# Layer-0 passage reworked: scores from the turned residual with centred weights, norm from the variance, new tick schedule

A Trainium2 kernel in raw Bass, reviewed for correctness before it was run.

## The reference

~~~python
import numpy as np
import jax
import jax.numpy as jnp
def _softmax(x, axis=-1):
    return jax.nn.softmax(x, axis=axis)
def _gelu(x):
    return jax.nn.gelu(x, approximate=True)
def _silu(x):
    return jax.nn.silu(x)
def _sigmoid(x):
    return jax.nn.sigmoid(x)
def _layernorm(x, axis=-1, eps=1e-5):
    m = jnp.mean(x, axis=axis, keepdims=True)
    v = jnp.var(x, axis=axis, keepdims=True)
    return (x - m) / jnp.sqrt(v + eps)
def _scatter_add(tgt, idx, src, axis=0):
    return tgt.at[idx].add(src)
def _segment_sum(src, seg, n):
    return jax.ops.segment_sum(src, seg, n)
kernel_name = 'mk_adj_resnorm_d2_adj_128_c4228a'
def setup_inputs(seed: int = 0):
    np.random.seed(seed)
    _w = jnp.asarray
    def _rec_inputs():
        import jax
        import jax.numpy as jnp
        _gk = jax.random.key(seed)
        x = -0.000929 + 1 * jax.random.normal(jax.random.fold_in(_gk, 1), (8192, 128), jnp.float32)
        _w = (1.0 + jnp.arange(8192, dtype=jnp.float32)) ** -0.5
        _w = _w / _w.mean()
        _pij = jnp.clip(0.000976562 * _w[:, None] * _w[None, :], 0.0, 1.0)
        _a = jax.random.uniform(jax.random.fold_in(_gk, 2), (8192, 8192)) < _pij
        _a = jnp.logical_or(_a, jnp.eye(8192, dtype=bool))
        _af = _a.astype(jnp.float32)
        _af = _af * jax.random.uniform(jax.random.fold_in(_gk, 3), (8192, 8192), jnp.float32, 0.05, 1)
        adj = _af
        return x, adj
    x, adj = _rec_inputs()
    def _L0_gnn_setup():
        import jax, jax.numpy as jnp
        import numpy as np
        N = 8192
        H = 128
        key = jax.random.key(seed)
        k_x, k_A, k_W = jax.random.split(key, 3)
        x = jax.random.normal(k_x, (N, H), dtype=jnp.float32)
        A = jax.random.uniform(k_A, (N, N), dtype=jnp.float32)
        alpha = jnp.array([0.5], dtype=jnp.float32)
        bound = 1.0 / np.sqrt(H)
        W = jax.random.uniform(k_W, (H, H), dtype=jnp.float32, minval=-bound, maxval=bound)
        b = jnp.zeros((H,), dtype=jnp.float32)
        t = jnp.zeros((1,), dtype=jnp.float32)
        return {'t': t, 'x': x, 'A': A, 'alpha': alpha, 'W': W, 'b': b}
    _L0_gnn_all = _L0_gnn_setup()
    _L0_gnn_in = {k: v for k, v in _L0_gnn_all.items() if k in ('t', 'alpha', 'W', 'b', )}
    del _L0_gnn_all
    def _L1_gnn_setup():
        import jax, jax.numpy as jnp
        import numpy as np
        MIN_NORM = 1e-15
        PROJ_EPS = 1e-05
        C = 1.0
        def artanh(x):
            x = jnp.clip(x, -1.0 + 1e-07, 1.0 - 1e-07)
            return 0.5 * (jnp.log1p(x) - jnp.log1p(-x))
        def logmap0(p, c):
            sqrt_c = c ** 0.5
            norm = jnp.maximum(jnp.linalg.norm(p, axis=-1, keepdims=True), MIN_NORM)
            return p * (artanh(sqrt_c * norm) / (sqrt_c * norm))
        def expmap0(u, c):
            sqrt_c = c ** 0.5
            norm = jnp.maximum(jnp.linalg.norm(u, axis=-1, keepdims=True), MIN_NORM)
            return jnp.tanh(sqrt_c * norm) * u / (sqrt_c * norm)
        def proj(x, c):
            norm = jnp.maximum(jnp.linalg.norm(x, axis=-1, keepdims=True), MIN_NORM)
            maxnorm = (1.0 - PROJ_EPS) / c ** 0.5
            return jnp.where(norm > maxnorm, x / norm * maxnorm, x)
        def dense_att(x, adj, w, b):
            d = x.shape[-1]
            s_left = x @ w[:d]
            s_right = x @ w[d:]
            score = jax.nn.sigmoid(s_left[:, None] + s_right[None, :] + b[0])
            return adj * score
        key = jax.random.key(seed)
        k1, k2, k3, k4 = jax.random.split(key, 4)
        n, d = (8192, 128)
        x = jax.random.normal(k1, (n, d), jnp.float32) * 0.01
        adj = (jax.random.uniform(k2, (n, n), jnp.float32) < 0.005).astype(jnp.float32)
        std = 1.0 / np.sqrt(2 * d)
        w_par = jax.random.normal(k3, (2 * d,), jnp.float32) * std
        w_chi = jax.random.normal(k4, (2 * d,), jnp.float32) * std
        b_par = jnp.zeros((1,), jnp.float32)
        b_chi = jnp.zeros((1,), jnp.float32)
        return {'x': x, 'adj': adj, 'w_par': w_par, 'b_par': b_par, 'w_chi': w_chi, 'b_chi': b_chi}
    _L1_gnn_all = _L1_gnn_setup()
    _L1_gnn_in = {k: v for k, v in _L1_gnn_all.items() if k in ('w_par', 'b_par', 'w_chi', 'b_chi', )}
    del _L1_gnn_all
    return {
        "x": x,
        "adj": adj,
        "L0_gnn_t": _L0_gnn_in["t"],
        "L0_gnn_alpha": _L0_gnn_in["alpha"],
        "L0_gnn_W": _L0_gnn_in["W"],
        "L0_gnn_b": _L0_gnn_in["b"],
        "L1_gnn_w_par": _L1_gnn_in["w_par"],
        "L1_gnn_b_par": _L1_gnn_in["b_par"],
        "L1_gnn_w_chi": _L1_gnn_in["w_chi"],
        "L1_gnn_b_chi": _L1_gnn_in["b_chi"],
    }
def reference(x, adj, L0_gnn_t, L0_gnn_alpha, L0_gnn_W, L0_gnn_b, L1_gnn_w_par, L1_gnn_b_par, L1_gnn_w_chi, L1_gnn_b_chi):
    import jax
    import jax.numpy as jnp
    def _L0_gnn_ref(t, x, A, alpha, W, b):
        import jax, jax.numpy as jnp
        import numpy as np
        N = 8192
        H = 128
        a = alpha[0]
        A_prime = a * A
        diag = jnp.diagonal(A_prime) + (1.0 - a)
        A_prime = A_prime.at[jnp.arange(N), jnp.arange(N)].set(diag)
        out_degree = A_prime.sum(axis=1)
        inv_deg = jnp.where(out_degree == 0.0, 0.0, 1.0 / out_degree)
        x = inv_deg[:, None] * A_prime @ x
        x = x @ W.T + b
        return jax.nn.relu(x)
    def _L1_gnn_ref(x, adj, w_par, b_par, w_chi, b_chi):
        import jax, jax.numpy as jnp
        import numpy as np
        MIN_NORM = 1e-15
        PROJ_EPS = 1e-05
        C = 1.0
        def artanh(x):
            x = jnp.clip(x, -1.0 + 1e-07, 1.0 - 1e-07)
            return 0.5 * (jnp.log1p(x) - jnp.log1p(-x))
        def logmap0(p, c):
            sqrt_c = c ** 0.5
            norm = jnp.maximum(jnp.linalg.norm(p, axis=-1, keepdims=True), MIN_NORM)
            return p * (artanh(sqrt_c * norm) / (sqrt_c * norm))
        def expmap0(u, c):
            sqrt_c = c ** 0.5
            norm = jnp.maximum(jnp.linalg.norm(u, axis=-1, keepdims=True), MIN_NORM)
            return jnp.tanh(sqrt_c * norm) * u / (sqrt_c * norm)
        def proj(x, c):
            norm = jnp.maximum(jnp.linalg.norm(x, axis=-1, keepdims=True), MIN_NORM)
            maxnorm = (1.0 - PROJ_EPS) / c ** 0.5
            return jnp.where(norm > maxnorm, x / norm * maxnorm, x)
        def dense_att(x, adj, w, b):
            d = x.shape[-1]
            s_left = x @ w[:d]
            s_right = x @ w[d:]
            score = jax.nn.sigmoid(s_left[:, None] + s_right[None, :] + b[0])
            return adj * score
        x_tangent = logmap0(x, C)
        adj_att_par = dense_att(x_tangent, adj, w_par, b_par)
        adj_att_chi = dense_att(x_tangent, adj.T, w_chi, b_chi)
        support_t = adj_att_chi @ x_tangent + adj_att_par @ x_tangent
        return proj(expmap0(support_t, C), C)
    x = _layernorm(x + _L0_gnn_ref(L0_gnn_t, x, adj, L0_gnn_alpha, L0_gnn_W, L0_gnn_b), axis=-1)
    x = _layernorm(x + _L1_gnn_ref(x, adj, L1_gnn_w_par, L1_gnn_b_par, L1_gnn_w_chi, L1_gnn_b_chi), axis=-1)
    return x
_drawn_inputs = setup_inputs
def setup_inputs(seed=0):
    import zlib
    import numpy as np
    out = dict(_drawn_inputs(seed))
    spreads = {'L0_gnn_b': (0.0, 0.1)}
    factors = {'L1_gnn_w_par': 3.801, 'L1_gnn_w_chi': 4.306}
    for name, (base, spread) in spreads.items():
        noise = np.random.default_rng([zlib.crc32(name.encode()), seed]).standard_normal(out[name].shape)
        drawn = base * np.exp(spread * noise) if base else spread * noise
        out[name] = jnp.asarray(drawn.astype(out[name].dtype))
    for name, factor in factors.items():
        out[name] = (out[name] * factor).astype(out[name].dtype)
    return out
~~~

## The kernel before

This version passed the check below.

Parts that the change does not touch are left out, as marked.

~~~python
from contextlib import ExitStack
import concourse.bass as bass
from concourse import mybir
F32 = mybir.dt.float32
ALU = mybir.AluOpType
ACT = mybir.ActivationFunctionType
N = 8192
P = 128
D = 128
BP = 1024
NPAN = N // BP
TPP = BP // P
BANK = 512
GC = 512
GT = GC // P
NG = N // GC
TURNED = 0
LN_EPS = 1e-5
MIN_NORM = 1e-15
CLIP = 1.0 - 1e-7
MAXNORM = 1.0 - 1e-5
CH = 2 * BP
UPP = N // P
PPP = UPP // 2
PAIRS = NPAN * PPP
EARLY = 3
RING = 7
EXTRA = 3
CB = 3
KB = 3
SB = 3
PE_LAG = 2
(T_EVAC, T_FOLD, T_DEG, T_INV, T_LIN, T_RES, T_STATS, T_STD, T_RSTD, T_X1, T_SQ, T_NRM, T_LOGA, T_LN, T_FAC, T_XT,
 T_TURN, T_XTT, T_PRP, T_PRCR, T_ROWS, T_COPY, T_LOADL) = (0, 0, 1, 2, 4, 6, 7, 8, 9, 10, 11, 12, 13, 14, 15, 16,
                                                           18, 18, 19, 20, 22, 23, 25)
T_LOADX, T_SCALEX = 25, 29
T_UNITS = 22
T_OWN = 27
LATE_PE = {2: T_DEG, 6: T_LIN, 27: T_TURN, 31: T_PRP, 34: T_ROWS}
LATE_ACT = {14: T_STD, 17: T_X1, 19: T_SQ, 21: T_NRM, 24: T_LN, 27: T_XT, 32: T_XTT, 39: T_COPY}
LATE_DVE = {5: T_INV, 10: T_RES, 11: T_STATS, 14: T_RSTD, 21: T_LOGA, 24: T_FAC, 34: T_PRCR}
def early_groups():
    groups = []
    for a in range(NPAN - 1):
        for p in range(min(EARLY, a + 1)):
            groups.append((p, range(0 if p == a else a * TPP, (a + 1) * TPP), a))
    return groups
def plan():
    unit_at, units, ends, waiting = {}, [], [], []
    groups = early_groups()
    for k, (p, tiles, a) in enumerate(groups):
        for jt in tiles:
            waiting.append((k, p, jt, (a + 1) * PPP + (T_OWN if p == a else T_UNITS)))
    for g in range(PAIRS):
        if waiting and waiting[0][3] <= g:
# ... lines 56 to 76 left out
UNIT_AT, UNIT, N_EARLY, GROUPS, ENDS = plan()
UNITS = len(UNIT)
GROUP_START = {0: 0} | {ENDS[k - 1] + 1: k for k in range(1, len(ENDS))}
LATE0 = N_EARLY
TURN = 4
BLOCK = [n for n in range(N_EARLY, UNITS) if UNIT[n][1] >= EARLY and UNIT[n][2] // TPP == UNIT[n][1]]
OWN = [n for i, n in enumerate(BLOCK) if i % TPP < TURN]
OWN_AT = {n: i for i, n in enumerate(OWN)}
BLOCK_AT = {n: i // TPP for i, n in enumerate(BLOCK)}
# ... lines 86 to 99 left out
FINALS = finals()
FIN_OF = {p: k for k, (p, _) in enumerate(FINALS)}
F_EVAC, F_SQUARE, F_NORMS, F_NORMS_SLOT, F_ROOT, F_FLOOR, F_INV, F_RSTD, F_SHIFT, F_TANH, F_MAPPED, F_INV2, F_SCALES, \
    F_NORM, F_TURN, F_SLOT, F_ADD, F_STATS, F_AGGR = 3, 4, 4, 6, 7, 8, 9, 9, 11, 12, 13, 14, 16, 14, 16, 18, 19, 20, 28
F_EPS = 30
F_STORE = 36
L_ROOT, L_RSTD, L_SHIFT, L_NORM = 34, 36, 37, 40
F_STEPS = 9
def f_steps(k, i):
    return k * F_STEPS + i
SLOT_TWO, SLOT_THREE = LATE0, LATE0 + 41
def slot_plan():
    plans = {"unit": {}, "norms": {}, "final": {}}
    holder = {0: ("layer 0", 0), 1: ("passage", 0), 2: None}
    starts = {b + F_NORMS_SLOT: ("norms", k) for k, (_, b) in enumerate(FINALS)}
    starts |= {b + F_SLOT: ("final", k) for k, (_, b) in enumerate(FINALS)}
    uses = []
    for n in range(UNITS):
        if n in starts:
            uses.append(starts[n] + (n,))
        uses.append(("unit", n, n))
    uses += [("norms", len(FINALS) - 1, UNITS), ("final", len(FINALS) - 1, UNITS)]
    last = 2
    for kind, i, n in uses:
        if n < SLOT_TWO:
            s = 2
        elif n < SLOT_THREE:
            s = 0 if last == 2 else 2
        else:
# ... lines 129 to 131 left out
        holder[s] = (kind, i)
    return plans["unit"], plans["norms"], plans["final"]
SLOT_OF_UNIT, SLOT_OF_NORMS, SLOT_OF_FINAL = slot_plan()
ROWS_GONE = max(k for k, (p, _, a) in enumerate(GROUPS) if p == 2 and a < NPAN - 1)
# ... lines 136 to 160 left out
LOADS = load_plan()
LOAD_OF = {(kind, j): (e, c) for kind, j, e, _, c in LOADS}
# ... lines 163 to 178 left out
ROWS_OF = row_plan()
# ... lines 180 to 196 left out
EVAC_AT_PAIR, EVAC_AT_UNIT = evac_plan()
ADDED = [sum(p < EARLY and p < a < NPAN - 1 for p, _, a in GROUPS[:k]) for k in range(len(GROUPS))]
ADDED_ALL = ADDED[-1]
ROW_LOAD_AT = {}
# ... lines 201 to 203 left out
MORE = LATE0 + 16
# ... lines 205 to 209 left out
APART = {n for n in range(MORE + 8, UNITS) if n % 8 == 2 and n not in OWN_AT}
SUMS = [n + 1 - sum(m in APART for m in range(n + 1)) for n in range(UNITS)]
LAST_OF_EARLY = {ENDS[k]: k for k, (p, _, a) in enumerate(GROUPS) if p < EARLY and a == NPAN - 1}
GROUP_OF_FINAL = [max(k for k, (q, _, _) in enumerate(GROUPS) if q == p) for p, _ in FINALS]
def adj_resnorm_kernel(nc, x_g, xT, g_blk, a_blk, WT, b_row, alpha, w_par, b_par, w_chi, b_chi, out):
    with ExitStack() as ctx:
        def sb(name, shape):
            return ctx.enter_context(nc.sbuf_tensor(name, shape, F32))
        def sem(name):
            return ctx.enter_context(nc.semaphore(name))
        ring = sb("ring", [P, RING * CH])
        xA = sb("xA", [P, N])
        xtA = sb("xtA", [P, N])
        acc = sb("acc", [P, EARLY * BP])
        scores = sb("scores", [P, 3, 2, BP])
        chi_few = sb("chi", [P, CB, BP])
        keys_few = sb("keys", [P, KB, BP])
        dsum = sb("dsum", [P, 2 * BP])
        yb = sb("yb", [P, BP])
        taken = sb("taken", [P, BP])
        res = sb("res", [P, BP])
        xTt = yb
        rows = xTt[0:TPP, 0:2 * P]
        prcr = sb("prcr", [P, UPP * 2])
        ones = sb("ones", [P, 1])
        ident = sb("ident", [P, P])
        WTs = sb("WTs", [P, D])
        w4 = sb("w4", [P, 4])
        scored = sb("scored", [P, 2 * TPP])
        bpc = sb("bpc", [P, 2])
        bpc2 = sb("bpc2", [P, 2 * TPP])
        bb = sb("bb", [P, D])
        alph = sb("alph", [P, 1])
        oma = sb("oma", [P, 1])
        epsc = sb("epsc", [P, 1])
        mv = sb("mv", [P, TPP, 2])
        bst = sb("bst", [P, TPP, 6])
        small = sb("small", [P, 20, TPP])
        (std, rstd, ss, nrm, nrm2, clp, om, rom, tt2, uu, lnu, um1, zz, ums, l1p,
         dg, sf, rc, inv, mb) = [small[:, k, :] for k in range(20)]
        fs = sb("fs", [P, 12, UPP])
        mvf = sb("mvf", [P, UPP, 2])
        bstf = sb("bstf", [P, TPP, 6])
        s_n, s_nm, s_th, s_rn, s_s1, s_n2, s_s, s_sd, s_rs, s_mb, s_fac, s_e = [fs[:, k, :] for k in range(12)]
        uT = dsum[:, 0:BP]
        sqT = dsum[:, BP:2 * BP]
        x1f = [yb, res]
        def entry(e):
            if e == RING + EXTRA:
# ... lines 259 to 276 left out
        ps = [ctx.enter_context(nc.psum_tensor(f"ps{k}", [P, CH], F32)) for k in range(2)]
        slots = [ps[0][:, 0:BP], ps[0][:, BP:CH], ps[1][:, 0:BP]]
        Y, E = slots[0], slots[1]
        outp = ps[1][:, BP:CH]
        plcl_d = nc.dram_tensor("plcl_d", [2, N], F32)
        const_in = sem("const_in")
        ident_ready = sem("ident_ready")
        oma_ready = sem("oma_ready")
# ... lines 285 to 297 left out
        xTs_scaled = sem("xTs_scaled")
        y_evac = sem("y_evac")
        h_ready = sem("h_ready")
        res_ready = sem("res_ready")
        var_ready = sem("var_ready")
        std_ready = sem("std_ready")
        mb_ready = sem("mb_ready")
        x1_ready = sem("x1_ready")
        ss_ready = sem("ss_ready")
        nrm_ready = sem("nrm_ready")
        u_ready = sem("u_ready")
        ln_ready = sem("ln_ready")
        fac_ready = sem("fac_ready")
        xt_ready = sem("xt_ready")
        xTp_ready = sem("xTp_ready")
        xTt_ready = sem("xTt_ready")
        prp_ready = sem("prp_ready")
        scored_ready = sem("scored_ready")
        prcr_ready = sem("prcr_ready")
        rowp_ready = sem("rowp_ready")
        rows_ready = sem("rows_ready")
# ... lines 319 to 346 left out
        N_CONST = 9
        def slot_free(eng, before):
# ... lines 349 to 359 left out
            else:
                eng.wait_ge(rows_ready, NPAN)
                eng.wait_ge(prcr_ready, NPAN)
        block = ctx.enter_context(nc.Block())
        @block.sync
# ... lines 365 to 412 left out
                             .rearrange("p (c e) -> p c e", e=2 * D)).then_inc(out_done, 16)
            sp.wait_ge(out_done, 16 * (NPAN + 1))
        @block.gpsimd
        def _(pool):
            pool.memset(ones[:, :], 1.0).then_inc(ident_ready, 1)
            pool.memset(epsc[:, :], LN_EPS).then_inc(ident_ready, 1)
            pool.memset(ident[:, :], 0.0).then_inc(ident_ready, 1)
            pool.wait_ge(ident_ready, 3)
            pool.affine_select(out=ident[:, :], in_=ident[:, :], compare_op=ALU.not_equal, fill=1.0, base=0,
                               pattern=[[-1, P]], channel_multiplier=1).then_inc(ident_ready, 1)
            def fold(r):
                pool.wait_ge(deg_added, (r + 1) * PPP)
                pool.tensor_tensor(out=dsum[:, 0:BP], in0=dsum[:, 0:BP], in1=dsum[:, BP:2 * BP],
                                   op=ALU.add).then_inc(folded, 1)
            def second_product(n):
                t, here, count = loaded("nat", n // 2)
                pool.wait_ge(here, count)
                pool.wait_ge(c_ready, n + 1)
                pool.tensor_tensor(out=chi(n), in0=chi(n), in1=half(t, n),
                                   op=ALU.mult).then_inc(m2_ready, 1)
            def add_taken(k):
                p, _, a = GROUPS[k]
# ... lines 435 to 437 left out
                pool.wait_ge(out_evac, k + 1)
                pool.tensor_tensor(out=at, in0=taken[:, :], in1=at, op=ALU.add).then_inc(acc_added, 1)
            def norm_floor(k):
                at = slice(k * TPP, (k + 1) * TPP)
                pool.wait_ge(f_norm, k + 1)
                pool.tensor_scalar(s_nm[:, at], s_n[:, at], MIN_NORM, None, ALU.max).then_inc(f_step, 1)
            def mapped_norm(k):
                at = slice(k * TPP, (k + 1) * TPP)
                pool.wait_ge(f_step, f_steps(k, 2))
                pool.wait_ge(f_tanh, k + 1)
                pool.tensor_tensor(out=s_s1[:, at], in0=s_th[:, at], in1=s_rn[:, at], op=ALU.mult).then_inc(f_step, 1)
                pool.wait_ge(f_step, f_steps(k, 3))
                pool.tensor_tensor(out=s_n2[:, at], in0=s_s1[:, at], in1=s_n[:, at], op=ALU.mult).then_inc(f_step, 1)
                pool.wait_ge(f_step, f_steps(k, 4))
                pool.tensor_scalar(s_n2[:, at], s_n2[:, at], MIN_NORM, None, ALU.max).then_inc(f_step, 1)
                pool.tensor_tensor(out=s_s1[:, at], in0=s_s1[:, at], in1=factors(k), op=ALU.mult).then_inc(f_step, 1)
            def factors(k):
                p, _ = FINALS[k]
                return s_fac[:, p * TPP:(p + 1) * TPP]
            def epsilon(k):
                at = slice(k * TPP, (k + 1) * TPP)
                pool.tensor_tensor(out=s_e[:, at], in0=factors(k), in1=factors(k), op=ALU.mult).then_inc(e_ready, 1)
                pool.wait_ge(e_ready, 2 * k + 1)
                pool.tensor_scalar(s_e[:, at], s_e[:, at], LN_EPS, None, ALU.mult).then_inc(e_ready, 1)
            def add_epsilon(k):
                at = slice(k * TPP, (k + 1) * TPP)
                pool.wait_ge(e_ready, 2 * k + 2)
                pool.wait_ge(fvar_ready, k + 1)
                pool.tensor_tensor(out=s_e[:, at], in0=mvf[:, at, 1], in1=s_e[:, at], op=ALU.add).then_inc(ve_ready, 1)
            def scales(k):
                at = slice(k * TPP, (k + 1) * TPP)
                pool.wait_ge(f_step, f_steps(k, 7))
                pool.tensor_scalar(s_s[:, at], s_s[:, at], MAXNORM, 1.0, ALU.mult, ALU.min).then_inc(f_step, 1)
                pool.wait_ge(f_step, f_steps(k, 8))
                pool.tensor_tensor(out=s_s[:, at], in0=s_s1[:, at], in1=s_s[:, at], op=ALU.mult).then_inc(f_step, 1)
            def shift(k):
                at = slice(k * TPP, (k + 1) * TPP)
                pool.wait_ge(rs_ready, k + 1)
                pool.tensor_tensor(out=s_mb[:, at], in0=mvf[:, at, 0], in1=s_rs[:, at], op=ALU.mult).then_inc(mb_raw, 1)
                pool.wait_ge(mb_raw, k + 1)
                pool.tensor_scalar(s_mb[:, at], s_mb[:, at], -1.0, None, ALU.mult).then_inc(bias_ready, 1)
            def final(k, i):
                if i == F_FLOOR:
# ... lines 481 to 500 left out
            for n in range(N_EARLY, UNITS):
                if n == LATE0 + 2 * T_FOLD:
                    fold(NPAN - 1)
                for k, (_, b) in enumerate(FINALS):
# ... lines 505 to 516 left out
        def _(act):
            def load_xT(r):
                if r > 0:
                    act.wait_ge(h_ready, r)
                    act.wait_ge(prp_ready, r)
                    act.wait_ge(rowp_ready, r)
                    act.wait_ge(rows_out, 32 * r)
                act.dma_start(yb[:, :], xT[:, r * BP:(r + 1) * BP]).then_inc(xT_in, 16)
            def scale_xT(r):
                act.wait_ge(xT_in, 16 * (r + 1))
                act.wait_ge(oma_ready, 1)
                act.activation(yb[:, :], yb[:, :], ACT.Copy, scale=oma[:, 0:1]).then_inc(xTs_scaled, 1)
            def deviation(r):
                act.wait_ge(var_ready, r + 1)
                act.activation(std, mv[:, :, 1], ACT.Sqrt, bias=epsc[:, 0:1]).then_inc(std_ready, 1)
            def normalise(r):
                act.wait_ge(mb_ready, r + 1)
                for k in range(TPP):
                    ins = act.activation(res[:, k * D:(k + 1) * D], res[:, k * D:(k + 1) * D], ACT.Identity,
                                         bias=mb[:, k:k + 1], scale=rstd[:, k:k + 1])
                ins.then_inc(x1_ready, 1)
                act.wait_ge(x1_ready, r + 1)
            def squares(r):
                act.wait_ge(h_ready, r + 1)
                for k in range(TPP):
                    ins = act.activation(xTt[:, k * D:(k + 1) * D], res[:, k * D:(k + 1) * D], ACT.Square,
                                         accum_out=ss[:, k:k + 1])
                ins.then_inc(ss_ready, 1)
            def norms(r):
                act.wait_ge(ss_ready, r + 1)
                act.activation(nrm, ss, ACT.Sqrt).then_inc(nrm_ready, 1)
            def logarithm(r):
                act.wait_ge(u_ready, r + 1)
                act.activation(lnu, uu, ACT.Ln).then_inc(ln_ready, 1)
            def tangent(r):
                act.wait_ge(fac_ready, r + 1)
                for k in range(TPP):
                    at = r * BP + k * D
                    ins = act.activation(xtA[:, at:at + D], res[:, k * D:(k + 1) * D], ACT.Copy, scale=s_fac[:, r * TPP + k:r * TPP + k + 1])
                ins.then_inc(xt_ready, 1)
            def copy_turned_tangent(r):
                act.wait_ge(xTp_ready, r + 1)
                act.wait_ge(ss_ready, r + 1)
                act.activation(xTt[:, :], E, ACT.Copy).then_inc(xTt_ready, 1)
            def copy_rows(r):
                act.wait_ge(rowp_ready, r + 1)
                act.activation(rows.rearrange("a (p t) -> a t p", t=2),
                               E[0:TPP, 0:2 * P].rearrange("a (t p) -> a t p", t=2), ACT.Copy).then_inc(rows_ready, 1)
                act.wait_ge(rows_ready, r + 1)
                for k in range(2):
                    act.dma_start(plcl_d[k, r * BP:(r + 1) * BP].rearrange("(c e) -> c e", e=2 * P),
                                  rows[k * TPP // 2:(k + 1) * TPP // 2, :]).then_inc(rows_out, 16)
            def load_rows(p, b):
                act.wait_ge(rows_out, 32 * (p + 1))
                for k in range(2):
                    act.dma_start(scores[:, b, k, :], plcl_d[k:k + 1, p * BP:(p + 1) * BP].to_broadcast([P, BP])) \
                        .then_inc(l_in[b], 16)
            def passage(r, tick):
                if tick == T_LOADX and r + 1 < NPAN:
                    load_xT(r + 1)
                if tick == T_SCALEX and r + 1 < NPAN:
                    scale_xT(r + 1)
                if tick == T_STD:
                    deviation(r)
                if tick == T_X1:
                    normalise(r)
                if tick == T_SQ:
                    squares(r)
                if tick == T_NRM:
                    norms(r)
                if tick == T_LN:
                    logarithm(r)
                if tick == T_XT:
                    tangent(r)
                if tick == T_XTT:
                    copy_turned_tangent(r)
                if tick == T_COPY:
                    copy_rows(r)
                if tick == T_LOADL and r < EARLY:
                    load_rows(r, r)
            def sigmoids(n):
                k, p, jt = UNIT[n]
                row, c, _ = rows_of(n)
                act.wait_ge(l_in[row], 32 * c)
                act.wait_ge(prcr_ready, jt // TPP + 1)
                b, before = buffer_of(n, CB)
                if before in APART:
# ... lines 604 to 609 left out
                act.activation(chi(n), scores[:, row, 1, :], ACT.Sigmoid,
                               bias=prcr[:, 2 * jt + 1:2 * jt + 2]).then_inc(c_ready, 1)
                if n in OWN_AT:
                    i = OWN_AT[n]
# ... lines 614 to 626 left out
                act.activation(dst, scores[:, row, 0, :], ACT.Sigmoid,
                               bias=prcr[:, 2 * jt:2 * jt + 1]).then_inc(p_ready, 1)
            def next_rows(k):
                b, _, e = ROWS_OF[k]
# ... lines 631 to 633 left out
            def take_out(k):
                p, _, a = GROUPS[k]
                act.wait_ge(kt_used, ENDS[k] + 1)
                if a == p:
                    act.activation(acc[:, p * BP:(p + 1) * BP], outp, ACT.Copy).then_inc(out_evac, 1)
                else:
                    act.wait_ge(acc_added, ADDED[k])
                    act.activation(taken[:, :], outp, ACT.Copy).then_inc(out_evac, 1)
            def evacuate(k):
                _, b = FINALS[k]
                act.wait_ge(kt_used, b)
                act.wait_ge(uT_ready, k)
                act.activation(uT, outp, ACT.Copy).then_inc(out_evac, 1)
            def evacuate_early_panel(k):
                p, _, _ = GROUPS[k]
                act.wait_ge(kt_used, ENDS[k] + 1)
                act.activation(acc[:, p * BP:(p + 1) * BP], outp, ACT.Copy).then_inc(out_evac, 1)
            def square(k):
                p, _ = FINALS[k]
                act.wait_ge(out_evac, GROUP_OF_FINAL[k] + 1)
                act.wait_ge(norms_ready, k)
                act.activation(sqT, uT if p >= EARLY else acc[:, p * BP:(p + 1) * BP], ACT.Square).then_inc(sq_ready, 1)
            def norm(k):
                at = slice(k * TPP, (k + 1) * TPP)
                act.wait_ge(norms_ready, k + 1)
                act.activation(s_n[:, at], slots[SLOT_OF_NORMS[k][0]][:, 0:TPP], ACT.Sqrt).then_inc(f_norm, 1)
            def final_deviation(k):
                at = slice(k * TPP, (k + 1) * TPP)
                act.wait_ge(ve_ready, k + 1)
                act.activation(s_sd[:, at], s_e[:, at], ACT.Sqrt).then_inc(f_dev, 1)
            def tanh(k):
                at = slice(k * TPP, (k + 1) * TPP)
                act.wait_ge(f_step, f_steps(k, 1))
                act.activation(s_th[:, at], s_nm[:, at], ACT.Tanh).then_inc(f_tanh, 1)
            def final_normalise(k, i):
# ... lines 669 to 673 left out
                if i == (TPP - 1 if k < NPAN - 1 else TPP // 2 - 1):
                    ins.then_inc(o_ready, 1)
            def final(k, step):
                if step == F_EVAC and FINALS[k][0] >= EARLY:
                    evacuate(k)
# ... lines 679 to 711 left out
            ):
                act.dma_start(dst, src).then_inc(const_in, 16)
            act.wait_ge(ident_ready, 4)
            for G in range(2, NG):
# ... lines 716 to 751 left out
        def _(dve):
            steps = [0]
            def step(ins):
                steps[0] += 1
                ins.then_inc(dve_step, 1)
                dve.wait_ge(dve_step, steps[0])
            def degree_sums(g):
# ... lines 759 to 761 left out
                if q < 2:
                    if q == 0:
                        dve.wait_ge(folded, r)
                    else:
                        dve.wait_ge(deg_ready, r)
                    dve.tensor_tensor(out=half(dsum, 1 - q), in0=half(t, 0), in1=half(t, 1), op=ALU.add) \
                        .then_inc(deg_added, 1)
                    return
                dve.wait_ge(deg_added, g)
                dve.tensor_tensor(out=dsum[:, :], in0=dsum[:, :], in1=t, op=ALU.add).then_inc(deg_added, 1)
            def evacuate_y(r):
                dve.wait_ge(y_first, r + 1)
                dve.wait_ge(xTs_scaled, r + 1)
                for h in range(BP // BANK):
# ... lines 776 to 778 left out
                    dve.scalar_tensor_tensor(out=yb[:, at], in0=Y[:, at], scalar=alph[:, 0:1], in1=yb[:, at],
                                             op0=ALU.mult, op1=ALU.add).then_inc(y_evac, 1)
            def inverse_degrees(r):
                dve.wait_ge(deg_ready, r + 1)
                step(dve.tensor_scalar(dg, E[:, 0:TPP], alph[:, 0:1], oma[:, 0:1], ALU.mult, ALU.add))
                step(dve.scalar_tensor_tensor(out=sf, in0=dg, scalar=0.0, in1=dg, op0=ALU.is_equal, op1=ALU.add))
                step(dve.reciprocal(rc, sf))
                dve.scalar_tensor_tensor(out=inv, in0=dg, scalar=0.0, in1=rc, op0=ALU.not_equal, op1=ALU.mult) \
                    .then_inc(inv_ready, 1)
            def residual(r):
                dve.wait_ge(h_ready, r + 1)
                dve.wait_ge(inv_ready, r + 1)
                dve.wait_ge(xt_ready, r)
                for k in range(TPP):
                    ins = dve.scalar_tensor_tensor(out=res[:, k * D:(k + 1) * D], in0=E[:, k * D:(k + 1) * D],
                                                   scalar=inv[:, k:k + 1], in1=bb[:, :], op0=ALU.mult, op1=ALU.add)
                step(ins)
                dve.scalar_tensor_tensor(out=res[:, :], in0=res[:, :], scalar=0.0, in1=xA[:, r * BP:(r + 1) * BP],
                                         op0=ALU.max, op1=ALU.add).then_inc(res_ready, 1)
            def statistics(r):
                dve.wait_ge(res_ready, r + 1)
                for k in range(TPP):
                    ins = dve.bn_stats(bst[:, k, :], res[:, k * D:(k + 1) * D])
                step(ins)
                for k in range(TPP):
                    ins = dve.bn_aggr(mv[:, k, :], bst[:, k, :])
                ins.then_inc(var_ready, 1)
            def inverse_deviation(r):
                dve.wait_ge(std_ready, r + 1)
                step(dve.reciprocal(rstd, std))
                dve.scalar_tensor_tensor(out=mb, in0=mv[:, :, 0], scalar=-1.0, in1=rstd,
                                         op0=ALU.mult, op1=ALU.mult).then_inc(mb_ready, 1)
            def log_map_argument(r):
                dve.wait_ge(nrm_ready, r + 1)
                step(dve.tensor_scalar(nrm2, nrm, MIN_NORM, None, ALU.max))
                step(dve.tensor_scalar(clp, nrm2, CLIP, None, ALU.min))
                step(dve.tensor_scalar(om, clp, -1.0, 1.0, ALU.mult, ALU.add))
                step(dve.reciprocal(rom, om))
                step(dve.scalar_tensor_tensor(out=tt2, in0=clp, scalar=2.0, in1=rom, op0=ALU.mult, op1=ALU.mult))
                dve.tensor_scalar(uu, tt2, 1.0, None, ALU.add).then_inc(u_ready, 1)
            def log_map_factor(r):
                dve.wait_ge(ln_ready, r + 1)
                step(dve.tensor_scalar(um1, uu, -1.0, None, ALU.add))
                step(dve.tensor_scalar(zz, um1, 0.0, None, ALU.is_equal))
                step(dve.tensor_tensor(out=ums, in0=um1, in1=zz, op=ALU.add))
                step(dve.reciprocal(um1, ums))
                step(dve.tensor_tensor(out=ums, in0=lnu, in1=um1, op=ALU.mult))
                step(dve.tensor_tensor(out=ums, in0=ums, in1=zz, op=ALU.add))
                step(dve.scalar_tensor_tensor(out=l1p, in0=ums, scalar=0.5, in1=tt2, op0=ALU.mult, op1=ALU.mult))
                step(dve.reciprocal(um1, nrm2))
                dve.tensor_tensor(out=s_fac[:, r * TPP:(r + 1) * TPP], in0=l1p, in1=um1, op=ALU.mult).then_inc(fac_ready, 1)
            def row_biases(r):
                dve.wait_ge(prp_ready, r + 1)
                dve.wait_ge(rowp_ready, r)
                four = E[:, 0:4 * TPP].rearrange("p (k s) -> p k s", s=4)
                dve.tensor_tensor(out=prcr[:, r * 2 * TPP:(r + 1) * 2 * TPP].rearrange("p (k s) -> p k s", s=2),
                                  in0=four[:, :, 2:4], in1=bpc2.rearrange("p (k s) -> p k s", s=2),
                                  op=ALU.add).then_inc(prcr_ready, 1)
                dve.tensor_copy(scored.rearrange("p (s k) -> p k s", s=2), four[:, :, 0:2]).then_inc(scored_ready, 1)
            def passage(r, tick):
                if tick == T_INV:
                    inverse_degrees(r)
                if tick == T_RES:
                    residual(r)
                if tick == T_STATS:
                    statistics(r)
                if tick == T_RSTD:
                    inverse_deviation(r)
                if tick == T_LOGA:
                    log_map_argument(r)
                if tick == T_FAC:
                    log_map_factor(r)
                if tick == T_PRCR:
                    row_biases(r)
            def first_product(n):
# ... lines 854 to 862 left out
                if n in APART:
                    dve.wait_ge(kt_used, n - KB + 1)
                dve.tensor_tensor(out=keys(n) if n in APART else s, in0=s, in1=other, op=ALU.mult).then_inc(m1_ready, 1)
            def key(n):
                if n in APART:
# ... lines 868 to 872 left out
                dve.tensor_tensor(out=keys(n), in0=slots[SLOT_OF_UNIT[n][0]], in1=chi(n),
                                  op=ALU.add).then_inc(k_ready, 1)
            def norm_inverse(k, i):
                at = slice(k * TPP, (k + 1) * TPP)
# ... lines 877 to 881 left out
            def add_residual(k):
# ... lines 883 to 886 left out
                else:
                    dve.wait_ge(xt_ready, NPAN)
                    dve.wait_ge(rowp_ready, NPAN)
                    dve.wait_ge(rows_out, 32 * NPAN)
# ... lines 891 to 929 left out
            def constants():
                dve.wait_ge(const_in, 16 * N_CONST)
                dve.tensor_scalar(oma[:, :], alph[:, :], -1.0, 1.0, ALU.mult, ALU.add).then_inc(oma_ready, 1)
                dve.wait_ge(oma_ready, 1)
                for k in range(TPP):
                    dve.tensor_copy(bpc2[:, 2 * k:2 * k + 2], bpc[:, :]).then_inc(bpc2_ready, 1)
                dve.wait_ge(bpc2_ready, TPP)
            for g in range(PAIRS):
                r, q = divmod(g, PPP)
                if r > 0 and q == T_EVAC:
                    evacuate_y(r - 1)
                if g - 1 in UNIT_AT:
                    key(UNIT_AT[g - 1])
                if g == 2:
# ... lines 944 to 950 left out
            for n in range(N_EARLY, UNITS):
                passage(NPAN - 1, LATE_DVE.get(n - LATE0))
                for k, (_, b) in enumerate(FINALS):
                    final(k, n - b)
# ... lines 955 to 967 left out
            for i in range(TPP // 2, TPP):
                t, j = x1f[k % 2][:, i * D:(i + 1) * D], k * TPP + i
                ins = dve.tensor_scalar(t, t, s_rs[:, j:j + 1], s_mb[:, j:j + 1], ALU.mult, ALU.add)
            ins.then_inc(o_half, 1)
        @block.tensor
        def _(pe):
# ... lines 974 to 994 left out
            def degrees(r):
                pe.wait_ge(folded, r + 1)
                pe.wait_ge(rows_ready, r)
                for k in range(TPP):
                    ins = pe.matmul(E[:, k:k + 1], columns(dsum, k), ones[:, 0:1], start=True, stop=True)
                ins.then_inc(deg_ready, 1)
            def linear(r):
                pe.wait_ge(y_evac, 2 * (r + 1))
                pe.wait_ge(inv_ready, r + 1)
                for k in range(TPP):
                    ins = pe.matmul(E[:, k * D:(k + 1) * D], columns(yb, k), WTs[:, :], start=True, stop=True)
                ins.then_inc(h_ready, 1)
            def turn_tangent(r):
                pe.wait_ge(xt_ready, r + 1)
                pe.wait_ge(res_ready, r + 1)
                for k in range(TPP):
                    at = r * BP + k * D
                    ins = pe.transpose(E[:, k * P:(k + 1) * P], xtA[:, at:at + D], ident[:, :])
                ins.then_inc(xTp_ready, 1)
            def column_scores(r):
                pe.wait_ge(xTt_ready, r + 1)
                for k in range(TPP):
                    ins = pe.matmul(E[:, 4 * k:4 * k + 4], xTt[:, k * P:(k + 1) * P], w4[:, :], start=True, stop=True)
                ins.then_inc(prp_ready, 1)
            def row_scores(r):
                pe.wait_ge(scored_ready, r + 1)
                pe.wait_ge(prcr_ready, r + 1)
                for t in range(2):
                    ins = pe.transpose(E[0:TPP, t * P:(t + 1) * P], scored[:, t:2 * TPP:2], ident[:, :])
                ins.then_inc(rowp_ready, 1)
            def passage(r, tick):
                if tick == T_DEG:
                    degrees(r)
                if tick == T_LIN:
                    linear(r)
                if tick == T_TURN:
                    turn_tangent(r)
                if tick == T_PRP:
                    column_scores(r)
                if tick == T_ROWS:
                    row_scores(r)
            def products(n):
                k, p, jt = UNIT[n]
# ... lines 1038 to 1040 left out
                if begins and p < EARLY and GROUPS[k][2] == NPAN - 1:
                    begins = False
                    pe.wait_ge(acc_added, ADDED_ALL)
                    for h in range(BP // BANK):
                        at = p * BP + h * BANK
                        pe.matmul(outp[:, h * BANK:(h + 1) * BANK], ident[:, :], acc[:, at:at + BANK],
                                  start=True, stop=False)
                pe.wait_ge(xt_ready, jt // TPP + 1)
                if n in APART:
                    pe.wait_ge(m1_ready, n + 1)
                else:
                    pe.wait_ge(k_ready, SUMS[n])
                for h in range(BP // BANK):
                    ins = pe.matmul(outp[:, h * BANK:(h + 1) * BANK], xtA[:, jt * D:(jt + 1) * D],
                                    keys(n)[:, h * BANK:(h + 1) * BANK], start=begins,
                                    stop=is_end(n) and n not in APART)
                if n in APART:
                    pe.wait_ge(m2_ready, n + 1)
                    for h in range(BP // BANK):
                        ins = pe.matmul(outp[:, h * BANK:(h + 1) * BANK], xtA[:, jt * D:(jt + 1) * D],
                                        chi(n)[:, h * BANK:(h + 1) * BANK], start=False, stop=is_end(n))
                ins.then_inc(kt_used, 1)
            def turn_own(n):
                s, before = SLOT_OF_UNIT[n]
                slot_free(pe, before)
                for k in range(TPP):
                    (t, here, count), h = natural_of_own(n, k)
                    pe.wait_ge(here, count)
                    ins = pe.transpose(columns(slots[s], k), columns(half(t, h), UNIT[n][2] % TPP), ident[:, :])
                ins.then_inc(own_turned, 1)
            def norms(k):
                pe.wait_ge(sq_ready, k + 1)
                s, before = SLOT_OF_NORMS[k]
                slot_free(pe, before)
                for j in range(TPP):
                    ins = pe.matmul(slots[s][:, j:j + 1], columns(sqT, j), ones[:, 0:1], start=True, stop=True)
                ins.then_inc(norms_ready, 1)
            def turn(k):
# ... lines 1079 to 1083 left out
                for j in range(TPP):
                    ins = pe.transpose(slots[s][:, j * D:(j + 1) * D], columns(src, j), ident[:, :])
                ins.then_inc(uT_ready, 1)
            for g in range(PAIRS):
                r, q = divmod(g, PPP)
                if g == PPP:
                    pe.wait_ge(const_in, 16 * N_CONST)
                    pe.wait_ge(ident_ready, 4)
                if r > 0:
                    passage(r - 1, q)
                pair(g)
                if g - PE_LAG in UNIT_AT:
                    products(UNIT_AT[g - PE_LAG])
            for g in range(PAIRS - PE_LAG, PAIRS):
                if g in UNIT_AT:
                    products(UNIT_AT[g])
            for n in range(N_EARLY, UNITS):
                passage(NPAN - 1, LATE_PE.get(n - LATE0))
                for k, (_, b) in enumerate(FINALS):
                    if n == b + F_NORMS:
                        norms(k)
                    if n == b + F_TURN:
                        turn(k)
                if n + 2 in OWN_AT:
                    turn_own(n + 2)
                products(n)
            norms(NPAN - 1)
            turn(NPAN - 1)
def kernel(x, adj, L0_gnn_t, L0_gnn_alpha, L0_gnn_W, L0_gnn_b, L1_gnn_w_par, L1_gnn_b_par, L1_gnn_w_chi, L1_gnn_b_chi):
# ... lines 1113 to 1129 left out
    args = [nc.dram_tensor(k, v.shape, mybir.dt.from_np(v.dtype), kind="ExternalInput").ap() for k, v in arrays.items()]
    out = nc.dram_tensor("out_0", (N, D), F32, kind="ExternalOutput").ap()
# ... lines 1132 to 1135 left out
~~~

## The change

The passage between the two layers is shortened by never forming the normalised x1. The raw residual is turned as soon as it exists and multiplied by score weights with their mean removed. The scores are then scaled per node by `xs = rstd * fac`, and the tangent comes straight from `res` as `xs * res + xb`. The norm of x1 is taken as `sqrt(D * var) * rstd`, which removes the normalise, square and norm steps, so tangent units can start eight ticks earlier (`T_UNITS = 14`, `T_OWN = 19`) and the third PSUM slot opens sooner.

~~~diff
--- before.py
+++ after.py
@@ -29,17 +29,16 @@
 CB = 3
 KB = 3
 SB = 3
 PE_LAG = 2
-(T_EVAC, T_FOLD, T_DEG, T_INV, T_LIN, T_RES, T_STATS, T_STD, T_RSTD, T_X1, T_SQ, T_NRM, T_LOGA, T_LN, T_FAC, T_XT,
- T_TURN, T_XTT, T_PRP, T_PRCR, T_ROWS, T_COPY, T_LOADL) = (0, 0, 1, 2, 4, 6, 7, 8, 9, 10, 11, 12, 13, 14, 15, 16,
-                                                           18, 18, 19, 20, 22, 23, 25)
+(T_EVAC, T_FOLD, T_DEG, T_INV, T_LIN, T_RES, T_STATS, T_STD, T_TURN, T_XTT, T_LOGA, T_PRP, T_LN, T_FAC, T_XT, T_PRCR, T_ROWS,
+ T_COPY, T_LOADL) = (0, 0, 1, 2, 4, 6, 7, 8, 8, 8, 9, 10, 10, 11, 12, 12, 14, 15, 17)
 T_LOADX, T_SCALEX = 25, 29
-T_UNITS = 22
-T_OWN = 27
-LATE_PE = {2: T_DEG, 6: T_LIN, 27: T_TURN, 31: T_PRP, 34: T_ROWS}
-LATE_ACT = {14: T_STD, 17: T_X1, 19: T_SQ, 21: T_NRM, 24: T_LN, 27: T_XT, 32: T_XTT, 39: T_COPY}
-LATE_DVE = {5: T_INV, 10: T_RES, 11: T_STATS, 14: T_RSTD, 21: T_LOGA, 24: T_FAC, 34: T_PRCR}
+T_UNITS = 14
+T_OWN = 19
+LATE_PE = {2: T_DEG, 6: T_LIN, 11: T_TURN, 16: T_PRP, 21: T_ROWS}
+LATE_ACT = {14: T_STD, 17: T_XTT, 19: T_LN, 23: T_XT, 27: T_COPY}
+LATE_DVE = {5: T_INV, 10: T_RES, 11: T_STATS, 15: T_LOGA, 20: T_FAC, 21: T_PRCR}
 def early_groups():
     groups = []
     for a in range(NPAN - 1):
         for p in range(min(EARLY, a + 1)):
@@ -106,9 +105,9 @@
 L_ROOT, L_RSTD, L_SHIFT, L_NORM = 34, 36, 37, 40
 F_STEPS = 9
 def f_steps(k, i):
     return k * F_STEPS + i
-SLOT_TWO, SLOT_THREE = LATE0, LATE0 + 41
+SLOT_TWO, SLOT_THREE = LATE0, LATE0 + 29
 def slot_plan():
     plans = {"unit": {}, "norms": {}, "final": {}}
     holder = {0: ("layer 0", 0), 1: ("passage", 0), 2: None}
     starts = {b + F_NORMS_SLOT: ("norms", k) for k, (_, b) in enumerate(FINALS)}
@@ -234,8 +233,9 @@
         ones = sb("ones", [P, 1])
         ident = sb("ident", [P, P])
         WTs = sb("WTs", [P, D])
         w4 = sb("w4", [P, 4])
+        mean_of = sb("mean_of", [P, P])
         scored = sb("scored", [P, 2 * TPP])
         bpc = sb("bpc", [P, 2])
         bpc2 = sb("bpc2", [P, 2 * TPP])
         bb = sb("bb", [P, D])
@@ -243,11 +243,12 @@
         oma = sb("oma", [P, 1])
         epsc = sb("epsc", [P, 1])
         mv = sb("mv", [P, TPP, 2])
         bst = sb("bst", [P, TPP, 6])
-        small = sb("small", [P, 20, TPP])
-        (std, rstd, ss, nrm, nrm2, clp, om, rom, tt2, uu, lnu, um1, zz, ums, l1p,
+        small = sb("small", [P, 22, TPP])
+        (std, rstd, root, nrm, nrm2, clp, om, rom, tt2, uu, lnu, um1, zz, ums, l1p,
          dg, sf, rc, inv, mb) = [small[:, k, :] for k in range(20)]
+        xs, xb = small[:, 20, :], small[:, 21, :]
         fs = sb("fs", [P, 12, UPP])
         mvf = sb("mvf", [P, UPP, 2])
         bstf = sb("bstf", [P, TPP, 6])
         s_n, s_nm, s_th, s_rn, s_s1, s_n2, s_s, s_sd, s_rs, s_mb, s_fac, s_e = [fs[:, k, :] for k in range(12)]
@@ -300,12 +301,10 @@
         h_ready = sem("h_ready")
         res_ready = sem("res_ready")
         var_ready = sem("var_ready")
         std_ready = sem("std_ready")
-        mb_ready = sem("mb_ready")
-        x1_ready = sem("x1_ready")
-        ss_ready = sem("ss_ready")
-        nrm_ready = sem("nrm_ready")
+        w4_ready = sem("w4_ready")
+        w4_centred = sem("w4_centred")
         u_ready = sem("u_ready")
         ln_ready = sem("ln_ready")
         fac_ready = sem("fac_ready")
         xt_ready = sem("xt_ready")
@@ -415,8 +414,9 @@
         @block.gpsimd
         def _(pool):
             pool.memset(ones[:, :], 1.0).then_inc(ident_ready, 1)
             pool.memset(epsc[:, :], LN_EPS).then_inc(ident_ready, 1)
+            pool.memset(mean_of[:, :], 1.0 / D).then_inc(w4_ready, 1)
             pool.memset(ident[:, :], 0.0).then_inc(ident_ready, 1)
             pool.wait_ge(ident_ready, 3)
             pool.affine_select(out=ident[:, :], in_=ident[:, :], compare_op=ALU.not_equal, fill=1.0, base=0,
                                pattern=[[-1, P]], channel_multiplier=1).then_inc(ident_ready, 1)
@@ -527,37 +527,23 @@
                 act.wait_ge(oma_ready, 1)
                 act.activation(yb[:, :], yb[:, :], ACT.Copy, scale=oma[:, 0:1]).then_inc(xTs_scaled, 1)
             def deviation(r):
                 act.wait_ge(var_ready, r + 1)
-                act.activation(std, mv[:, :, 1], ACT.Sqrt, bias=epsc[:, 0:1]).then_inc(std_ready, 1)
-            def normalise(r):
-                act.wait_ge(mb_ready, r + 1)
-                for k in range(TPP):
-                    ins = act.activation(res[:, k * D:(k + 1) * D], res[:, k * D:(k + 1) * D], ACT.Identity,
-                                         bias=mb[:, k:k + 1], scale=rstd[:, k:k + 1])
-                ins.then_inc(x1_ready, 1)
-                act.wait_ge(x1_ready, r + 1)
-            def squares(r):
-                act.wait_ge(h_ready, r + 1)
-                for k in range(TPP):
-                    ins = act.activation(xTt[:, k * D:(k + 1) * D], res[:, k * D:(k + 1) * D], ACT.Square,
-                                         accum_out=ss[:, k:k + 1])
-                ins.then_inc(ss_ready, 1)
-            def norms(r):
-                act.wait_ge(ss_ready, r + 1)
-                act.activation(nrm, ss, ACT.Sqrt).then_inc(nrm_ready, 1)
+                act.activation(std, mv[:, :, 1], ACT.Sqrt, bias=epsc[:, 0:1])
+                act.activation(root, mv[:, :, 1], ACT.Sqrt, scale=float(D)).then_inc(std_ready, 1)
             def logarithm(r):
                 act.wait_ge(u_ready, r + 1)
                 act.activation(lnu, uu, ACT.Ln).then_inc(ln_ready, 1)
             def tangent(r):
                 act.wait_ge(fac_ready, r + 1)
                 for k in range(TPP):
                     at = r * BP + k * D
-                    ins = act.activation(xtA[:, at:at + D], res[:, k * D:(k + 1) * D], ACT.Copy, scale=s_fac[:, r * TPP + k:r * TPP + k + 1])
+                    ins = act.activation(xtA[:, at:at + D], res[:, k * D:(k + 1) * D], ACT.Identity,
+                                         bias=xb[:, k:k + 1], scale=xs[:, k:k + 1])
                 ins.then_inc(xt_ready, 1)
-            def copy_turned_tangent(r):
+            def copy_turned_residual(r):
                 act.wait_ge(xTp_ready, r + 1)
-                act.wait_ge(ss_ready, r + 1)
+                act.wait_ge(h_ready, r + 1)
                 act.activation(xTt[:, :], E, ACT.Copy).then_inc(xTt_ready, 1)
             def copy_rows(r):
                 act.wait_ge(rowp_ready, r + 1)
                 act.activation(rows.rearrange("a (p t) -> a t p", t=2),
@@ -577,20 +563,14 @@
                 if tick == T_SCALEX and r + 1 < NPAN:
                     scale_xT(r + 1)
                 if tick == T_STD:
                     deviation(r)
-                if tick == T_X1:
-                    normalise(r)
-                if tick == T_SQ:
-                    squares(r)
-                if tick == T_NRM:
-                    norms(r)
+                if tick == T_XTT:
+                    copy_turned_residual(r)
                 if tick == T_LN:
                     logarithm(r)
                 if tick == T_XT:
                     tangent(r)
-                if tick == T_XTT:
-                    copy_turned_tangent(r)
                 if tick == T_COPY:
                     copy_rows(r)
                 if tick == T_LOADL and r < EARLY:
                     load_rows(r, r)
@@ -788,8 +768,9 @@
             def residual(r):
                 dve.wait_ge(h_ready, r + 1)
                 dve.wait_ge(inv_ready, r + 1)
                 dve.wait_ge(xt_ready, r)
+                dve.wait_ge(xTp_ready, r)
                 for k in range(TPP):
                     ins = dve.scalar_tensor_tensor(out=res[:, k * D:(k + 1) * D], in0=E[:, k * D:(k + 1) * D],
                                                    scalar=inv[:, k:k + 1], in1=bb[:, :], op0=ALU.mult, op1=ALU.add)
                 step(ins)
@@ -802,15 +783,12 @@
                 step(ins)
                 for k in range(TPP):
                     ins = dve.bn_aggr(mv[:, k, :], bst[:, k, :])
                 ins.then_inc(var_ready, 1)
-            def inverse_deviation(r):
+            def log_map_argument(r):
                 dve.wait_ge(std_ready, r + 1)
                 step(dve.reciprocal(rstd, std))
-                dve.scalar_tensor_tensor(out=mb, in0=mv[:, :, 0], scalar=-1.0, in1=rstd,
-                                         op0=ALU.mult, op1=ALU.mult).then_inc(mb_ready, 1)
-            def log_map_argument(r):
-                dve.wait_ge(nrm_ready, r + 1)
+                step(dve.tensor_tensor(out=nrm, in0=root, in1=rstd, op=ALU.mult))
                 step(dve.tensor_scalar(nrm2, nrm, MIN_NORM, None, ALU.max))
                 step(dve.tensor_scalar(clp, nrm2, CLIP, None, ALU.min))
                 step(dve.tensor_scalar(om, clp, -1.0, 1.0, ALU.mult, ALU.add))
                 step(dve.reciprocal(rom, om))
@@ -825,26 +803,31 @@
                 step(dve.tensor_tensor(out=ums, in0=lnu, in1=um1, op=ALU.mult))
                 step(dve.tensor_tensor(out=ums, in0=ums, in1=zz, op=ALU.add))
                 step(dve.scalar_tensor_tensor(out=l1p, in0=ums, scalar=0.5, in1=tt2, op0=ALU.mult, op1=ALU.mult))
                 step(dve.reciprocal(um1, nrm2))
-                dve.tensor_tensor(out=s_fac[:, r * TPP:(r + 1) * TPP], in0=l1p, in1=um1, op=ALU.mult).then_inc(fac_ready, 1)
+                fac = s_fac[:, r * TPP:(r + 1) * TPP]
+                step(dve.tensor_tensor(out=fac, in0=l1p, in1=um1, op=ALU.mult))
+                step(dve.tensor_tensor(out=xs, in0=rstd, in1=fac, op=ALU.mult))
+                dve.scalar_tensor_tensor(out=xb, in0=mv[:, :, 0], scalar=-1.0, in1=xs,
+                                         op0=ALU.mult, op1=ALU.mult).then_inc(fac_ready, 1)
             def row_biases(r):
                 dve.wait_ge(prp_ready, r + 1)
                 dve.wait_ge(rowp_ready, r)
+                dve.wait_ge(fac_ready, r + 1)
                 four = E[:, 0:4 * TPP].rearrange("p (k s) -> p k s", s=4)
-                dve.tensor_tensor(out=prcr[:, r * 2 * TPP:(r + 1) * 2 * TPP].rearrange("p (k s) -> p k s", s=2),
-                                  in0=four[:, :, 2:4], in1=bpc2.rearrange("p (k s) -> p k s", s=2),
-                                  op=ALU.add).then_inc(prcr_ready, 1)
-                dve.tensor_copy(scored.rearrange("p (s k) -> p k s", s=2), four[:, :, 0:2]).then_inc(scored_ready, 1)
+                scale = xs.rearrange("p (k s) -> p k s", s=1).to_broadcast([P, TPP, 2])
+                at = prcr[:, r * 2 * TPP:(r + 1) * 2 * TPP]
+                step(dve.tensor_tensor(out=at.rearrange("p (k s) -> p k s", s=2), in0=four[:, :, 2:4], in1=scale, op=ALU.mult))
+                dve.tensor_tensor(out=scored.rearrange("p (s k) -> p k s", s=2), in0=four[:, :, 0:2], in1=scale,
+                                  op=ALU.mult).then_inc(scored_ready, 1)
+                dve.tensor_tensor(out=at, in0=at, in1=bpc2[:, :], op=ALU.add).then_inc(prcr_ready, 1)
             def passage(r, tick):
                 if tick == T_INV:
                     inverse_degrees(r)
                 if tick == T_RES:
                     residual(r)
                 if tick == T_STATS:
                     statistics(r)
-                if tick == T_RSTD:
-                    inverse_deviation(r)
                 if tick == T_LOGA:
                     log_map_argument(r)
                 if tick == T_FAC:
                     log_map_factor(r)
@@ -933,8 +916,10 @@
                 dve.wait_ge(oma_ready, 1)
                 for k in range(TPP):
                     dve.tensor_copy(bpc2[:, 2 * k:2 * k + 2], bpc[:, :]).then_inc(bpc2_ready, 1)
                 dve.wait_ge(bpc2_ready, TPP)
+                dve.wait_ge(w4_ready, 2)
+                dve.tensor_tensor(out=w4[:, :], in0=w4[:, :], in1=E[:, 0:4], op=ALU.subtract).then_inc(w4_centred, 1)
             for g in range(PAIRS):
                 r, q = divmod(g, PPP)
                 if r > 0 and q == T_EVAC:
                     evacuate_y(r - 1)
@@ -1003,14 +988,12 @@
                 pe.wait_ge(inv_ready, r + 1)
                 for k in range(TPP):
                     ins = pe.matmul(E[:, k * D:(k + 1) * D], columns(yb, k), WTs[:, :], start=True, stop=True)
                 ins.then_inc(h_ready, 1)
-            def turn_tangent(r):
-                pe.wait_ge(xt_ready, r + 1)
+            def turn_residual(r):
                 pe.wait_ge(res_ready, r + 1)
                 for k in range(TPP):
-                    at = r * BP + k * D
-                    ins = pe.transpose(E[:, k * P:(k + 1) * P], xtA[:, at:at + D], ident[:, :])
+                    ins = pe.transpose(E[:, k * P:(k + 1) * P], res[:, k * D:(k + 1) * D], ident[:, :])
                 ins.then_inc(xTp_ready, 1)
             def column_scores(r):
                 pe.wait_ge(xTt_ready, r + 1)
                 for k in range(TPP):
@@ -1027,9 +1010,9 @@
                     degrees(r)
                 if tick == T_LIN:
                     linear(r)
                 if tick == T_TURN:
-                    turn_tangent(r)
+                    turn_residual(r)
                 if tick == T_PRP:
                     column_scores(r)
                 if tick == T_ROWS:
                     row_scores(r)
@@ -1086,12 +1069,16 @@
                 ins.then_inc(uT_ready, 1)
             for g in range(PAIRS):
                 r, q = divmod(g, PPP)
                 if g == PPP:
-                    pe.wait_ge(const_in, 16 * N_CONST)
                     pe.wait_ge(ident_ready, 4)
+                    pe.wait_ge(w4_centred, 1)
                 if r > 0:
                     passage(r - 1, q)
+                if g == 2:
+                    pe.wait_ge(const_in, 16 * N_CONST)
+                    pe.wait_ge(w4_ready, 1)
+                    pe.matmul(E[:, 0:4], mean_of[:, :], w4[:, :], start=True, stop=True).then_inc(w4_ready, 1)
                 pair(g)
                 if g - PE_LAG in UNIT_AT:
                     products(UNIT_AT[g - PE_LAG])
             for g in range(PAIRS - PE_LAG, PAIRS):
~~~

## The check

The check is the build for the chip, then a run in the instruction-level simulator with its race detector on. The run must end, and the outputs must be finite and agree with the reference within bounds. The ways it can end:

A. it passes
B. a data race: two accesses to the same memory (SBUF, PSUM or DRAM) that nothing orders, a PSUM bank conflict among them
C. a semaphore race: a wait that different increments can meet, or an increment or clear that is not ordered with a wait and can change what the wait sees
D. deadlock or hang: instructions wait on each other for ever, whether the build finds the cycle, the simulator stops, or the run times out
E. NaN or inf turns up in an output or on the way
F. wrong values: finite, but they differ from the reference by more than the check allows
G. a read of memory that was never written or still holds another tile's data, or an access out of bounds
H. the build refuses the kernel: no space, an operand or instruction that the hardware rules do not allow, or a check of the builder such as low-precision accumulation
I. the chip stops the program with an error

## The review, before the run

**Algebra.** x_t = xs·(res − m), so x_t·w = xs·(res·(w − mean w)). The `mean_of` matmul gives mean w on every partition. `root*rstd` equals the norm of x1. All of this is sound.

**Weight centring.**
- Pool's memset takes `w4_ready` to 1; PE waits for 1 and its matmul takes it to 2; DVE waits for 2.
- PE waits for `const_in` before reading `w4`. It also waits for `w4_centred` at `g == PPP`, before `degrees(0)` overwrites E and before any `column_scores`.
- E lies in banks 2–3 and Y in banks 0–1, so the matmul at `g == 2` leaves Y's sums alone.

**Buffers per panel.**
- `res`: `residual` now waits for both `xt_ready` and `xTp_ready`, which covers ACT and PE readers.
- `xs`, `xb`: rewritten only after `residual` of the next panel has waited for `xt_ready`.
- `std`, `root`: the next write waits for `var_ready`, after DVE's stepped reads.
- `prcr`: its product is stepped before the bias is added, and `row_scores` waits for both semaphores.
- E through one panel: `deg_ready`, `inv_ready`, `h_ready`, `res_ready`, `xTp_ready`, `xTt_ready`, `prp_ready`, `scored_ready`/`prcr_ready`, `rowp_ready`, `rows_ready`. The chain is complete if each step runs once.

**Space.** The listed SBUF tensors come to about 212,300 bytes per partition. The Trainium skill's SBUF page gives about 208 KiB (212,992 bytes) usable. It is tight but fits with small padding.

**Schedule.** Most gaps between neighbouring dependent stages in the pair loop are kept or widened. `SLOT_THREE` stays two units behind the late `T_COPY` (29 against 27, formerly 41 against 39). PE's `T_PRP` at 16 against ACT's `T_XTT` at 17 repeats the old offset of one.

**Ticks as names of stages: least trust.** The late tables do not name functions. They give tick numbers, and `passage` runs every stage whose tick matches. That needs ticks to be distinct on each engine.
- PE has 1, 4, 8, 10, 14 and DVE has 2, 6, 7, 9, 11, 12; both are distinct.
- ACT has `T_STD = 8` and `T_XTT = 8`. In the old table they were 8 and 18.
- In the pair loop a tick comes once per panel, so running both stages at tick 8 is right.
- In the late loop `LATE_ACT = {14: T_STD, 17: T_XTT, ...}` becomes `{14: 8, 17: 8, ...}`. The ACT late loop is not shown; taking it to call `passage(NPAN - 1, LATE_ACT.get(...))` as PE and DVE do, both stages run at unit 14 and again at unit 17.

The consequences for panel 7:
1. At 14, `deviation(7)` and `copy_turned_residual(7)` run; `std_ready` and `xTt_ready` reach 8.
2. PE at 16 waits for `xTt_ready` ≥ 8, already met. It reads `xTt` and writes scores to `E[:, 0:32]`.
3. At 17 ACT repeats the copy. Its waits (`xTp_ready` ≥ 8, `h_ready` ≥ 8) are long satisfied. It reads all of E and overwrites `xTt` (`yb`).

Nothing orders step 3 against step 2. The wait in `column_scores` accepts the first copy, and ACT at 17 has no wait on `prp_ready`. Slot and chi reuse on ACT concern units two or three back, not PE's stage at 16. So PE's write of E meets ACT's read in the same bank, and PE's read of `xTt` meets ACT's write. If the second copy were to meet DVE's read of the same E columns, that would be harmless by itself.

The repeated `deviation(7)` may also rewrite `std` and `root` while DVE's `log_map_argument`, at 15, reads them.

The extra increments (both semaphores end at 9) starve no wait, so a hang is unlikely. The race detector should stop on the unordered accesses before values are compared.

Chances: A 6%, B 85%, C 2%, D 3%, E 0.5%, F 1.5%, G 0.5%, H 1%, I 0.5%.

Forecast: B.

## The result

The version failed with a data race.

~~~text
RaceCondition: Single-core race (core 0)
WRITE(small) without proper synchronization with prior op READ(small) which is DVE instruction #1023, but this WRITE is only synchronized with DVE instructions through #1022.
Prior Instruction I-9991 : DVE Reciprocal wait:S[std_ready]>=8 out=[dt.float32@small_set+8:[[176, 128], [1, 8]]] in=[dt.float32@small_set:[[176, 128], [1, 8]]]  update:S[dve_step]++1
Current Instruction I-5081 : ACT Activation wait:S[var_ready]>=8 out=[dt.float32@small_set:[[176, 128], [1, 8]]] in=[dt.float32@mv_set+1:[[16, 128], [2, 8]], dt.float32@epsc_set:[[1, 128], [1, 1]], 1, 0] func=ActivationFunctionType.Sqrt 
~~~

## The repair

A later version passed the same check. Against the failing version:

~~~diff
--- before.py
+++ after.py
@@ -25,19 +25,19 @@
 PAIRS = NPAN * PPP
 EARLY = 3
 RING = 7
 EXTRA = 3
 CB = 3
 KB = 3
 SB = 3
 PE_LAG = 2
 (T_EVAC, T_FOLD, T_DEG, T_INV, T_LIN, T_RES, T_STATS, T_STD, T_TURN, T_XTT, T_LOGA, T_PRP, T_LN, T_FAC, T_XT, T_PRCR, T_ROWS,
- T_COPY, T_LOADL) = (0, 0, 1, 2, 4, 6, 7, 8, 8, 8, 9, 10, 10, 11, 12, 12, 14, 15, 17)
+ T_COPY, T_LOADL) = (0, 0, 1, 2, 4, 6, 7, 8, 8, 9, 9, 10, 10, 11, 12, 12, 14, 15, 17)
 T_LOADX, T_SCALEX = 25, 29
 T_UNITS = 14
 T_OWN = 19
 LATE_PE = {2: T_DEG, 6: T_LIN, 11: T_TURN, 16: T_PRP, 21: T_ROWS}
 LATE_ACT = {14: T_STD, 17: T_XTT, 19: T_LN, 23: T_XT, 27: T_COPY}
 LATE_DVE = {5: T_INV, 10: T_RES, 11: T_STATS, 15: T_LOGA, 20: T_FAC, 21: T_PRCR}
 def early_groups():
     groups = []
     for a in range(NPAN - 1):
~~~

## Why

**The fault.** The change moves `T_XTT` from 18 to 8, and `T_STD` was already 8. The late tables name a stage by its tick alone. `LATE_ACT = {14: T_STD, 17: T_XTT, 19: T_LN, 23: T_XT, 27: T_COPY}` therefore holds the value 8 under both 14 and 17. ACT's `passage` uses independent tests, `if tick == T_STD:` and then `if tick == T_XTT:`, so each call with tick 8 runs both stages.

In the pair loop a panel should see each tick once, so the shared value does no harm there. For the last panel ACT runs `deviation(7)` and `copy_turned_residual(7)` at late unit 14, and both again at unit 17. ACT's late loop is among the lines left out; its PE and DVE counterparts call `passage(NPAN - 1, LATE_PE.get(n - LATE0))` and `passage(NPAN - 1, LATE_DVE.get(n - LATE0))`.

**The message.** `small` has 22 rows of 8, which is the stride of 176. Offset 0 is `std` and offset 8 is `rstd`. The prior instruction is therefore `dve.reciprocal(rstd, std)` in `log_map_argument(7)`, which waits for `std_ready` at 8. The current instruction is the first activation of `deviation(7)`: Sqrt of `mv[:, :, 1]` with bias `epsc`, after `var_ready` at 8.

The counts show that this is the repeat.
- Panels 0 to 6 bring `std_ready` to 7.
- The eighth increment sits on the `root` activation, which follows the `std` write of the same call.
- A DVE read that needs 8 comes after the first `deviation(7)`, so a write that has to follow that read must be a second `deviation(7)`.

Events in order:
1. At unit 14 ACT writes `std` and `root`, and `std_ready` reaches 8.
2. At unit 15 DVE takes the reciprocal of `std`.
3. At unit 17 ACT writes `std` again. Its own wait, `var_ready` at 8, was met by `statistics(7)` before step 1.

In the lines shown, ACT first waits on a result of `log_map_argument(7)` through `u_ready` in `logarithm`, at unit 19. The tool says that ACT was ordered with DVE through #1022, one short of the reciprocal at #1023. Which wait brought it to #1022 is not shown.

In `passage`, `deviation` comes before the copy, so the `std` write stands ahead of the second copy in ACT's program. The second copy also has nothing shown that orders it: it reads `E` and writes `xTt`, while PE's `column_scores(7)` at unit 16 was released by the first copy. The run stopped before reporting any such conflict.

**The repair.** It changes one number: `T_XTT` becomes 9. `LATE_ACT` is then `{14: 8, 17: 9, 19: 10, 23: 12, 27: 15}`, and all ACT ticks differ. `deviation(7)` runs only at 14 and `copy_turned_residual(7)` only at 17. This is a cure, since the surplus write and copy no longer exist; no wait was added to quiet the checker.

In the pair loop the turned residual is now copied one tick later, still before `T_PRP = 10`. `T_TURN = 8` on PE and `T_LOGA = 9` on DVE share numbers with ACT stages, but each engine tests only its own stages, so these matches are harmless.

The rest of the change is unaltered in the passing version: `mean_of` and the centred `w4`, the norm from the variance, `xs` and `xb`, the wait on `xTp_ready` in `residual`, and `SLOT_THREE = LATE0 + 29`. None of it causes this failure. Whether the failing version would also have given wrong values was not run.

## On a chip

The reported rewrite of `std` puts back the same values from the same `mv`, so by the code it should not change the result. The second copy is the real danger: it can read `E` while PE writes score columns in the same bank, and the Trainium skill's PSUM page says such an overlap raises `PSUM_COLLISION` and mostly gives the reader wrong data, which could reach `xTt` while PE still reads its later blocks. Whether the two would overlap in time is not run.

## The review in hindsight

The letter and the cause were right. The deciding step was to evaluate the late table as numbers, "`{14: 8, 17: 8, ...}`", against a `passage` that fires on every matching tick, and to compare ticks per engine.

The emphasis was slightly off. The lead was the copy against `column_scores`, while the reported access came second, as "may also rewrite `std` and `root`". `passage` tests `T_STD` before `T_XTT`, so at unit 17 the `std` write precedes the copy. With `u_ready` at unit 19 as ACT's next shown wait on that DVE work, this conflict could have been named first and more firmly.

One statement is wrong: a late copy meeting DVE's read of `E` was called "harmless by itself". The Trainium skill's PSUM page counts two engines reading one bank and quadrant as a collision too. The forecast did not rest on it.

## What to carry to other kernels

When stages are dispatched by comparing a tick number, check that the numbers are distinct on each engine after every reschedule. Expand tables built from those names into plain numbers: two stages may share a tick where it comes once per trip, yet both run twice where a table lists that value under two keys. Where the waits are `wait_ge` on counts that only rise, a repeated stage passes its own waits at once, because its producers have already counted up, so look for what orders its second write after the readers that its first run released.
